# A change to a kernel

A Trainium2 kernel in raw Bass. Each change is traced through the code before it is run; then its result is given, and at the end why.

## The inputs

From the reference program:

~~~python
kernel_name = 'mk_seq_preln_d1_jaxref_r8_66da82'
_drawn_inputs = setup_inputs
def setup_inputs(seed: int=0):
    np.random.seed(seed)
    _w = jnp.asarray
    def _L0_attn_setup():
        import jax, jax.numpy as jnp
        import numpy as np
        key = jax.random.key(seed)
        ks = jax.random.split(key, 6)
        Bsz, S, H, N = (4, 512, 128, 32)
        return {'x': jax.random.normal(ks[0], (Bsz, S, H), jnp.float32), 'A': jax.random.normal(ks[1], (N, N), jnp.float32) * 0.01, 'Bm': jax.random.normal(ks[2], (N, N), jnp.float32) * 0.01, 'C': jax.random.normal(ks[3], (H, N), jnp.float32) * 0.01, 'D': jnp.full((H,), 0.01, jnp.float32), 'W_in': jax.random.normal(ks[4], (N, H), jnp.float32) / np.sqrt(H).astype(np.float32), 'b_in': jnp.zeros((N,), jnp.float32)}
    _L0_attn_in = _L0_attn_setup()
    def _L0_ffn_setup():
        import jax, jax.numpy as jnp
        import numpy as np
        D_MODEL = 128
        NUM_EXPERTS = 8
        HIDDEN = 512
        TOP_K = 2
        key = jax.random.key(seed)
        ks = jax.random.split(key, 6)
        x = jax.random.normal(ks[0], (2, 128, D_MODEL), dtype=jnp.float32)
        gate_w = jax.random.normal(ks[1], (NUM_EXPERTS, D_MODEL), dtype=jnp.float32) * (1.0 / np.sqrt(D_MODEL))
        w1 = jax.random.normal(ks[2], (NUM_EXPERTS, HIDDEN, D_MODEL), dtype=jnp.float32) * (1.0 / np.sqrt(D_MODEL))
        b1 = jax.random.normal(ks[3], (NUM_EXPERTS, HIDDEN), dtype=jnp.float32) * 0.01
        w2 = jax.random.normal(ks[4], (NUM_EXPERTS, D_MODEL, HIDDEN), dtype=jnp.float32) * (1.0 / np.sqrt(HIDDEN))
        b2 = jax.random.normal(ks[5], (NUM_EXPERTS, D_MODEL), dtype=jnp.float32) * 0.01
        return {'x': x, 'gate_w': gate_w, 'w1': w1, 'b1': b1, 'w2': w2, 'b2': b2}
    _L0_ffn_in = _L0_ffn_setup()
    _d = {'L0_attn_x': _L0_attn_in['x'], 'L0_attn_A': _L0_attn_in['A'], 'L0_attn_Bm': _L0_attn_in['Bm'], 'L0_attn_C': _L0_attn_in['C'], 'L0_attn_D': _L0_attn_in['D'], 'L0_attn_W_in': _L0_attn_in['W_in'], 'L0_attn_b_in': _L0_attn_in['b_in'], 'L0_ffn_gate_w': _L0_ffn_in['gate_w'], 'L0_ffn_w1': _L0_ffn_in['w1'], 'L0_ffn_b1': _L0_ffn_in['b1'], 'L0_ffn_w2': _L0_ffn_in['w2'], 'L0_ffn_b2': _L0_ffn_in['b2']}
    _x0 = _d['L0_attn_x']
    _d['L0_attn_x'] = jax.random.normal(jax.random.fold_in(jax.random.key(seed), 1), (16, 256, 128), dtype=_x0.dtype)
    del _x0
    return _d
def setup_inputs(seed=0):
    import zlib
    import numpy as np
    out = dict(_drawn_inputs(seed))
    spreads = {'L0_attn_D': (0.009999999776482582, 0.6), 'L0_attn_b_in': (0.0, 0.8)}
    factors = {'L0_attn_A': 8.0,
     'L0_attn_Bm': 3.528,
     'L0_attn_C': 3.329,
     'L0_attn_W_in': 3.179,
     'L0_ffn_b1': 8.0,
     'L0_ffn_b2': 8.0}
    for name, (base, spread) in spreads.items():
        noise = np.random.default_rng([zlib.crc32(name.encode()), seed]).standard_normal(out[name].shape)
        drawn = base * np.exp(spread * noise) if base else spread * noise
        out[name] = jnp.asarray(drawn.astype(out[name].dtype))
    for name, factor in factors.items():
        out[name] = (out[name] * factor).astype(out[name].dtype)
    return out
~~~

## The kernel

This version passes the check below. Lines that stand in the diff are not repeated here, as marked.

~~~python
import concourse.bass as bass
from concourse import mybir
from contextlib import ExitStack
FP32 = mybir.dt.float32
ALU = mybir.AluOpType
ACT = mybir.ActivationFunctionType
AX = mybir.AxisListType
P = 128
D = 128
N = 32
J = 4
TILES = 8
COLS = TILES * J
SEQ_CHUNKS = 64
SEQS = 2
G = 4
GT = TILES // G
DOUBLINGS = 6
E = 8
# ... lines 20 to 26 stand in the diff
            return ctx.enter_context(nc.sbuf_tensor(name, shape, dt))
        def sem(name):
            return ctx.enter_context(nc.semaphore(name))
        bank = [ctx.enter_context(nc.psum_tensor(f"bank{k}", [P, 512], FP32)) for k in range(8)]
        x_sb = sb("x_sb", [P, TILES, J, D])
        A_sb = sb("A_sb", [N, N])
        AT_sb = sb("AT_sb", [N, N])
        BmT_sb = sb("BmT_sb", [N, N])
        Bm_sb = sb("Bm_sb", [N, N])
        CT_sb = sb("CT_sb", [N, D])
        Win_sb = sb("Win_sb", [N, D])
# ... lines 38 to 50 stand in the diff
        sq = sb("sq", [N, DOUBLINGS, 2, N])
        sqrep = sb("sqrep", [N, DOUBLINGS, G, N])
        bd = sb("bd", [P, DOUBLINGS, P])
        Gst = sb("Gst", [D, (2 * J - 1) * N])
        Msum = sb("Msum", [N, J, N])
        v0 = sb("v0", [N, 1])
        BA = sb("BA", [N, P])
        hbias = sb("hbias", [P, 1])
        bdC = sb("bdC", [P, J, D])
        Rc = sb("Rc", [P, J, D])
        stats = sb("stats", [P, COLS, 6])
        mean = sb("mean", [P, COLS])
        var = sb("var", [P, COLS])
# ... lines 64 to 87 stand in the diff
        s_v = sem("s_v")
        s_a = sem("s_a")
        s_set = sem("s_set")
        s_st = sem("s_st")
        s_var = sem("s_var")
        s_sd = sem("s_sd")
        s_xh = sem("s_xh")
        s_T = sem("s_T")
        s_xhT = sem("s_xhT")
        s_H = sem("s_H")
        s_hloc = sem("s_hloc")
        s_e = sem("s_e")
        s_sc = sem("s_sc")
        s_car = sem("s_car")
        s_y = sem("s_y")
        s_x2 = sem("s_x2")
        s_xd = sem("s_xd")
        s_T2 = sem("s_T2")
        s_xhT2 = sem("s_xhT2")
# ... lines 107 to 152 stand in the diff
                    pool.wait_ge(s_x[h], 16)
# ... lines 154 to 166 stand in the diff
                act.wait_ge(s_var, layer + 1)
                nc.scalar.activation(sd[:, :], var[:, :], ACT.Sqrt).then_inc(s_sd, 1)
            root(0)
            with act.Fori(0, TILES) as i:
                act.wait_ge(s_T, i + 1)
                nc.scalar.activation(xhT[:, i, :, :], bank[0][:, :], ACT.Identity).then_inc(s_xhT, 1)
                act.wait_ge(s_H, i + 1)
                nc.scalar.activation(hloc[:, i, :], bank[1][:, 0:P], ACT.Identity,
                                     bias=hbias[:, :]).then_inc(s_hloc, 1)
            root(1)
            with act.Fori(0, TILES) as i:
# ... lines 178 to 196 stand in the diff
            def link(ins):
                chain[0] += 1
                ins.then_inc(s_v, 1)
                dve.wait_ge(s_v, chain[0])
            nc.vector.memset(Gst[:], 0.0)
            nc.vector.memset(bd[:], 0.0)
            link(nc.vector.memset(ebuf[:], 0.0))
            dve.wait_ge(s_small, 16 * SMALL)
            dve.wait_ge(s_pool, 3)
            nc.vector.tensor_copy(Apow[:, 0, :], ident[0:N, 0:N])
            nc.vector.tensor_copy(ATpow[:, 0, :], ident[0:N, 0:N])
            nc.vector.tensor_copy(Apow[:, 1, :], A_sb[:, :])
            nc.vector.tensor_copy(ATpow[:, 1, :], AT_sb[:, :]).then_inc(s_set, 1)
            S = bank[7]
            dve.wait_ge(s_pe, 1)
            nc.vector.tensor_copy(v0[:, :], bank[5][0:N, 0:1])
            for k in range(2, J + 1):
                dve.wait_ge(s_pe, k)
                nc.vector.tensor_copy(Apow[:, k, :], S[0:N, 0:N])
                nc.vector.tensor_copy(ATpow[:, k, :], S[0:N, N:2 * N]).then_inc(s_set, 1)
            link(nc.vector.tensor_copy(sq[:, 0, :, :].rearrange("n a m -> n (a m)"), S[0:N, 0:2 * N]))
            for k in range(J + 1):
                nc.vector.tensor_copy(ATrep[:, k, :, :], ATpow[:, k, :].unsqueeze(1).to_broadcast([N, G, N]))
            nc.vector.tensor_copy(Msum[:, 0, :], Apow[:, 0, :])
            link(nc.vector.tensor_tensor(Msum[:, 1, :], Apow[:, 0, :], Apow[:, 1, :], ALU.add))
            link(nc.vector.tensor_tensor(Msum[:, 2, :], Msum[:, 1, :], Apow[:, 2, :], ALU.add))
            nc.vector.tensor_tensor(Msum[:, 3, :], Msum[:, 2, :], Apow[:, 3, :], ALU.add).then_inc(s_set, 1)
            for k in range(DOUBLINGS):
                nc.vector.tensor_copy(sqrep[:, k, :, :],
                                      sq[:, k, 1, :].unsqueeze(1).to_broadcast([N, G, N])).then_inc(s_set, 1)
                dve.wait_ge(s_pe, J + 1 + k)
                if k < DOUBLINGS - 1:
                    nc.vector.tensor_copy(sq[:, k + 1, :, :].rearrange("n a m -> n (a m)"), S[0:N, 0:2 * N])
                for g in range(G):
                    last = nc.vector.tensor_copy(bd[N * g:N * g + N, k, N * g:N * g + N],
                                                 S[N * g:N * g + N, 2 * N:3 * N])
                if k < DOUBLINGS - 1:
                    link(last)
                else:
                    last.then_inc(s_set, 1)
            dve.wait_ge(s_pe, J + 1 + DOUBLINGS)
            nc.vector.tensor_copy(BA[:, :], S[0:N, 0:P]).then_inc(s_set, 1)
            dve.wait_ge(s_pe, J + 2 + DOUBLINGS)
            nc.vector.tensor_copy(Gst[:, (J - 1) * N:(2 * J - 1) * N], S[:, 0:J * N])
            nc.vector.tensor_copy(hbias[:, :], S[:, J * N:J * N + 1]).then_inc(s_set, 1)
            dve.wait_ge(s_pe, J + 3 + DOUBLINGS)
            nc.vector.tensor_copy(Rc[:, :, :].rearrange("n j d -> n (j d)"), bank[6][:, :]).then_inc(s_set, 1)
            def statistics(i, src):
                for j in range(J):
                    last = nc.vector.bn_stats(stats[:, bass.ds(J * i + j, 1), :].rearrange("p a s -> p (a s)"),
                                              src[:, i, j, :])
                last.then_inc(s_st, 1)
            def moments(layer):
                dve.wait_ge(s_st, TILES * (layer + 1))
                nc.vector.tensor_tensor(mean[:, :], stats[:, :, 1], stats[:, :, 4], ALU.add)
                nc.vector.tensor_tensor(tn[:, :], stats[:, :, 1], stats[:, :, 4], ALU.subtract)
                link(nc.vector.tensor_tensor(var[:, :], stats[:, :, 2], stats[:, :, 5], ALU.add))
                nc.vector.tensor_scalar(mean[:, :], mean[:, :], 0.5, None, ALU.mult)
                link(nc.vector.tensor_tensor(tn[:, :], tn[:, :], tn[:, :], ALU.mult))
                link(nc.vector.tensor_scalar(tn[:, :], tn[:, :], 0.25, EPS, ALU.mult, ALU.add))
                nc.vector.scalar_tensor_tensor(var[:, :], var[:, :], 1.0 / D, tn[:, :],
                                               ALU.mult, ALU.add).then_inc(s_var, 1)
                dve.wait_ge(s_sd, layer + 1)
                link(nc.vector.reciprocal(rs[:, :], sd[:, :]))
                link(nc.vector.tensor_tensor(tn[:, :], rs[:, :], rs[:, :], ALU.mult))
                link(nc.vector.tensor_tensor(tn[:, :], tn[:, :], var[:, :], ALU.mult))
                link(nc.vector.tensor_scalar(tn[:, :], tn[:, :], -0.5, 1.5, ALU.mult, ALU.add))
# ... lines 264 to 270 stand in the diff
            for h in range(2):
                dve.wait_ge(s_x[h], 16)
            with dve.Fori(0, TILES) as i:
                statistics(i, x_sb)
            moments(0)
            with dve.Fori(0, TILES) as i:
                normalise(i, x_sb)
            dve.wait_ge(s_hloc, TILES)
            for g in range(G):
                last = nc.vector.tensor_copy(
                    ebuf[N * g:N * g + N, :, 1:],
                    hloc[P - N:P, GT * g:GT * g + GT, :].rearrange("n t (s c) -> n (t s) c", s=SEQS))
            last.then_inc(s_e, 1)
            for k in range(DOUBLINGS):
                step = 1 << k
                dve.wait_ge(s_sc, k + 1)
                dve.wait_ge(s_e, k + 1)
                nc.vector.tensor_tensor(
                    ebuf[:, :, 1 + step:], ebuf[:, :, 1 + step:],
                    bank[2][:, 0:GT * P].rearrange("n (s c) -> n s c", c=SEQ_CHUNKS)[:, :, 0:SEQ_CHUNKS - step],
                    ALU.add).then_inc(s_e, 1)
            dve.wait_ge(s_e, DOUBLINGS + 1)
            nc.vector.tensor_copy(cbuf[:, :, :].rearrange("n t (s c) -> n (t s) c", s=SEQS),
                                  ebuf[:, :, 0:SEQ_CHUNKS]).then_inc(s_car, 1)
            dve.wait_ge(s_xd, TILES)
            for i in range(TILES):
                dve.wait_ge(s_y, i + 1)
                x_tile = x_sb[:, i, :, :].rearrange("q j d -> q (j d)")
                nc.vector.tensor_tensor(x_tile, x_tile, bank[i % 2][:, :], ALU.add).then_inc(s_x2, 1)
                dve.wait_ge(s_x2, i + 1)
                statistics(i, x_sb)
# ... lines 302 to 348 stand in the diff
            mm = nc.tensor.matmul
            pe.wait_ge(s_small, 16 * SMALL)
            pe.wait_ge(s_pool, 3)
            pe.wait_ge(s_set, 1)
            mm(bank[5][0:N, 0:1], BmT_sb[:, :], bin_sb[:, :], start=True, stop=True).then_inc(s_pe, 1)
            for k in range(2, J + 1):
                pe.wait_ge(s_set, k - 1)
                mm(S[0:N, 0:N], AT_sb[:, :], Apow[:, k - 1, :], start=True, stop=True)
                mm(S[0:N, N:2 * N], A_sb[:, :], ATpow[:, k - 1, :], start=True, stop=True).then_inc(s_pe, 1)
            for k in range(DOUBLINGS):
                pe.wait_ge(s_set, J + 2 + k)
                mm(S[0:N, 0:N], sq[:, k, 1, :], sq[:, k, 0, :], start=True, stop=True)
                mm(S[0:N, N:2 * N], sq[:, k, 0, :], sq[:, k, 1, :], start=True, stop=True)
                mm(S[:, 2 * N:3 * N], sqrep[:, k, :, :].rearrange("n g m -> n (g m)"), ident[0:N, 0:N],
                   start=True, stop=True).then_inc(s_pe, 1)
            base = J + 1 + DOUBLINGS
            pe.wait_ge(s_set, base + 1)
            mm(S[0:N, 0:P], Bm_sb[:, :], Apow[:, 0:J, :].rearrange("n j m -> n (j m)"),
               start=True, stop=True).then_inc(s_pe, 1)
            pe.wait_ge(s_set, base + 2)
            mm(S[:, 0:P], Win_sb[:, :], BA[:, :], start=True, stop=True)
            mm(S[:, P:P + 1], Msum[:, :, :].rearrange("n j m -> n (j m)"), v0[:, :],
               start=True, stop=True).then_inc(s_pe, 1)
            for j in range(J):
                last = mm(bank[6][:, j * D:j * D + D], ATrep[:, j + 1, :, :].rearrange("n g m -> n (g m)"),
                          CT_sb[:, :], start=True, stop=True)
            last.then_inc(s_pe, 1)
            pe.wait_ge(s_set, base + 4)
# ... lines 377 to 383 stand in the diff
                    last = mm(bank[1][:, 0:P], Gst[:, (J - 1 - j) * N:(2 * J - 1 - j) * N], xhT[:, i, j, :],
                              start=(j == 0), stop=(j == J - 1))
                last.then_inc(s_H, 1)
            for k in range(DOUBLINGS):
                pe.wait_ge(s_e, k + 1)
                mm(bank[2][:, 0:GT * P].rearrange("n (s c) -> n s c", c=SEQ_CHUNKS), bd[:, k, :], ebuf[:, :, 1:],
                   start=True, stop=True).then_inc(s_sc, 1)
            pe.wait_ge(s_car, 1)
            for i in range(TILES):
                g = i // GT
                if i >= 2:
                    pe.wait_ge(s_x2, i - 1)
                mm(bank[i % 2][:, :], hloc[:, i, :], bdC[:, :, :].rearrange("n j d -> n (j d)"),
                   start=True, stop=False)
                mm(bank[i % 2][:, :], cbuf[N * g:N * g + N, i % GT, :],
                   Rc[N * g:N * g + N, :, :].rearrange("n j d -> n (j d)"), start=False, stop=True).then_inc(s_y, 1)
            pe.wait_ge(s_x2, TILES)
# ... lines 401 to 440 stand in the diff
    import concourse.bacc as bacc
    from concourse.bass_utils import run_bass_kernel_spmd
    a = [np.asarray(v) for v in (L0_attn_x, L0_attn_A, L0_attn_Bm, L0_attn_C, L0_attn_D, L0_attn_W_in, L0_attn_b_in,
                                 L0_ffn_gate_w, L0_ffn_w1, L0_ffn_b1, L0_ffn_w2, L0_ffn_b2)]
    x, A, Bm, C, Dv, W_in, b_in, gate_w, w1, b1, w2, b2 = a
# ... lines 446 to 462 stand in the diff
~~~

## The check

Each version is built for the chip and then run in the instruction-level simulator with its race detector on. The run must end, and the outputs must be finite and agree with the reference within bounds. A version can fail by a data race, a semaphore race, a deadlock, NaN or inf, wrong values, a read of memory that it has not written, or a refusal by the build. The simulator fills memory that was never written with NaN and refuses most reads of bytes that still belong to an earlier tile.

## Change 1, to the kernel above

~~~diff
--- before.py
+++ after.py
@@ -20,7 +20,21 @@
 HID = 512
 HC = HID // P
 EPS = 1e-5
-def build(nc, x, A, AT, BmT, Bm, CT, Dv, W_in, b_in, gateT, w1T, b1, w2T, b2, out):
+TOKENS = TILES * J * P
+TOP = 2
+B = 2 * P
+UB = B // P
+NB = (TOP * TOKENS + E * (B - 1)) // B
+NU = NB * UB
+ROW = D + E
+WST = HID + HC * D + HC + 1
+RING = 4
+LOOPED = (NB - RING + 1) // RING * RING
+HALF = TOKENS // 2
+FP16 = mybir.dt.float16
+BF16 = mybir.dt.bfloat16
+I32 = mybir.dt.int32
+def build(nc, x, A, AT, BmT, Bm, CT, Dv, W_in, b_in, gateT, wall, xg, out):
     ctx = ExitStack()
     with ctx:
         def sb(name, shape, dt=FP32):
@@ -38,13 +52,19 @@
         bin_sb = sb("bin_sb", [N, 1])
         Dbc = sb("Dbc", [P, D])
         gateT_sb = sb("gateT_sb", [D, E])
-        w1_sb = sb("w1_sb", [D, E, HID])
-        b1_sb = sb("b1_sb", [P, E * HC])
-        w2_sb = sb("w2_sb", [P, E, HC, D])
-        b2_sb = sb("b2_sb", [D, E])
+        w_sb = sb("w_sb", [P, E, WST])
         ident = sb("ident", [P, P])
-        esel = sb("esel", [E, E, P])
         eiota = sb("eiota", [P, COLS, E])
+        lower = sb("lower", [P, P], BF16)
+        ones = sb("ones", [P, P], BF16)
+        restart = sb("restart", [P, E, COLS])
+        steps = sb("steps", [P, E, TOKENS // B])
+        biota = sb("biota", [1, NB, E])
+        riota = sb("riota", [P, P], FP16)
+        uiota = sb("uiota", [P, NU], FP16)
+        code = sb("code", [P, TOP * COLS])
+        spare = sb("spare", [P, NB, UB])
+        zrow = sb("zrow", [P, ROW])
         Apow = sb("Apow", [N, J + 1, N])
         ATpow = sb("ATpow", [N, J + 1, N])
         ATrep = sb("ATrep", [N, J + 1, G, N])
@@ -64,24 +84,44 @@
         sd = sb("sd", [P, COLS])
         rs = sb("rs", [P, COLS])
         tn = sb("tn", [P, COLS])
-        xh = sb("xh", [P, TILES, J, D])
+        xh = sb("xh", [P, TILES, J, ROW])
         xhT = sb("xhT", [D, TILES, J, P])
         hloc = sb("hloc", [P, TILES, P])
         ebuf = sb("ebuf", [P, GT * SEQS, SEQ_CHUNKS + 1])
         cbuf = sb("cbuf", [P, GT, P])
         lg = sb("lg", [P, COLS, E])
-        comb = sb("comb", [P, COLS, E])
-        tmp = sb("tmp", [P, 4, COLS, E])
+        ex = sb("ex", [P, COLS, E])
+        pr = sb("pr", [P, COLS, E])
+        oh = sb("oh", [P, TOP, COLS, E])
+        both = sb("both", [P, COLS, E], BF16)
         r1 = sb("r1", [P, 6, COLS])
-        combT = sb("combT", [E, TILES, J * P])
-        hsb = sb("hsb", [P, HC, 512])
-        bcs = sb("bcs", [P, 512])
-        tt = sb("tt", [P, 512])
-        acc = sb("acc", [P, 512])
+        tot = sb("tot", [P, E, COLS])
+        upto = sb("upto", [P, E, COLS])
+        cmp_ = sb("cmp_", [P, E, TOKENS // B])
+        nblk = sb("nblk", [P, E])
+        cum = sb("cum", [P, E])
+        first = sb("first", [P, E])
+        bcmp = sb("bcmp", [1, NB, E])
+        bexp = sb("bexp", [1, NB])
+        bexp_i = sb("bexp_i", [1, NB], I32)
+        slot = sb("slot", [P, TOP * COLS])
+        slot_i = sb("slot_i", [P, 3, TOP * COLS], I32)
+        s_in = sb("s_in", [P, 2, TOP * COLS])
+        R = sb("R", [P, TOP * COLS, P], FP16)
+        O = sb("O", [P, TOP * COLS, NU], FP16)
+        dc = sb("dc", [P, 2, NU])
+        idx = sb("idx", [P, NU], I32)
+        ring_i = sb("ring_i", [P, RING * UB], I32)
+        xr = sb("xr", [P, RING, UB, ROW])
+        xgT = sb("xgT", [D, 2, B])
+        wst = sb("wst", [P, 2, WST])
+        hsb = sb("hsb", [P, HC, B])
+        yT = sb("yT", [D, B])
+        ys = sb("ys", [P, 2, UB, D])
         s_small = sem("s_small")
         s_x = [sem(f"s_x{i}") for i in range(2)]
-        s_w1 = sem("s_w1")
-        s_w2 = sem("s_w2")
+        s_w = sem("s_w")
+        s_const = sem("s_const")
         s_id = sem("s_id")
         s_pool = sem("s_pool")
         s_pe = sem("s_pe")
@@ -107,46 +147,85 @@
         s_g = sem("s_g")
         s_exp = sem("s_exp")
         s_lgm = sem("s_lgm")
-        s_cT = sem("s_cT")
-        s_cTs = sem("s_cTs")
+        s_zero = sem("s_zero")
+        s_both = sem("s_both")
+        s_rank = sem("s_rank")
+        s_share = sem("s_share")
+        s_res = sem("s_res")
+        s_rows = sem("s_rows")
+        s_RO = sem("s_RO")
+        s_idx = sem("s_idx")
+        s_be = sem("s_be")
+        s_ring = sem("s_ring")
+        s_gat = [sem(f"s_gat{k}") for k in range(RING)]
+        s_tx = sem("s_tx")
+        s_xgT = sem("s_xgT")
+        s_wst = sem("s_wst")
         s_up = sem("s_up")
         s_h = sem("s_h")
-        s_bc = sem("s_bc")
-        s_bcs = sem("s_bcs")
         s_dn = sem("s_dn")
-        s_free = sem("s_free")
-        s_add = sem("s_add")
-        s_oT = sem("s_oT")
-        s_yo = sem("s_yo")
-        s_out = sem("s_out")
+        s_yT = sem("s_yT")
+        s_ot = sem("s_ot")
+        s_ys = sem("s_ys")
+        s_sca = [sem(f"s_sca{k}") for k in range(2)]
         block = ctx.enter_context(nc.Block())
         x_v = x.rearrange("(i q j) d -> i q (j d)", q=P, j=J)
-        out_v = out.rearrange("(i q j) d -> i q (j d)", q=P, j=J)
-        SMALL = 11 + G
+        out_v = out[0:TOKENS, :].rearrange("(i q j) d -> i q (j d)", q=P, j=J)
+        xg_v = xg[0:TOKENS, :].rearrange("(i q j) w -> i q j w", q=P, j=J)
+        CONSTS = 3 + 6 + 2 * TOP + 2
+        SMALL = 9 + G
+        def scattered(turn, k):
+            return 16 * UB * (turn * (RING // 2) + k // 2 + 2)
         @block.sync
         def _(sp):
             for h in range(2):
                 sp.dma_start(x_sb[:, 4 * h:4 * h + 4, :, :].rearrange("q i j d -> q i (j d)"),
                              x_v[4 * h:4 * h + 4].rearrange("i q n -> q i n")).then_inc(s_x[h], 16)
-            sp.dma_start(w1_sb[:, :, :], w1T).then_inc(s_w1, 16)
-            sp.dma_start(w2_sb[:, :, :, :], w2T).then_inc(s_w2, 16)
+            sp.dma_start(w_sb[:, :, :], wall).then_inc(s_w, 16)
             with sp.Fori(0, TILES) as i:
-                sp.wait_ge(s_yo, i + 1)
+                sp.wait_ge(s_x2, i + 1)
                 sp.dma_start(out_v[bass.ds(i, 1)].rearrange("a q n -> q (a n)"),
-                             x_sb[:, bass.ds(i, 1), :, :].rearrange("q a j d -> q (a j d)")).then_inc(s_out, 16)
-            sp.wait_ge(s_out, 16 * TILES)
+                             x_sb[:, bass.ds(i, 1), :, :].rearrange("q a j d -> q (a j d)")).then_inc(s_res, 16)
+            with sp.Fori(0, TILES) as i:
+                sp.wait_ge(s_xh, TILES + i + 1)
+                sp.dma_start(xg_v[bass.ds(i, 1), :, :, 0:D].rearrange("a q j d -> q (a j) d"),
+                             xh[:, bass.ds(i, 1), :, 0:D].rearrange("q a j d -> q (a j) d")).then_inc(s_rows, 16)
+            sp.wait_ge(s_share, 1)
+            for i in range(TILES):
+                sp.dma_start(xg_v[i, :, :, D:ROW], xh[:, i, :, D:ROW]).then_inc(s_rows, 16)
         @block.gpsimd
         def _(pool):
             nc.gpsimd.memset(ident[:], 0.0).then_inc(s_id, 1)
-            nc.gpsimd.memset(esel[:], 1.0).then_inc(s_id, 1)
             nc.gpsimd.memset(bdC[:], 0.0).then_inc(s_id, 1)
-            pool.wait_ge(s_id, 3)
+            pool.wait_ge(s_id, 2)
             nc.gpsimd.affine_select(out=ident[:], in_=ident[:], compare_op=ALU.not_equal, fill=1.0, base=0,
                                     pattern=[[-1, P]], channel_multiplier=1).then_inc(s_pool, 1)
-            nc.gpsimd.affine_select(out=esel[:], in_=esel[:], compare_op=ALU.is_equal, fill=0.0, base=0,
-                                    pattern=[[-1, E], [0, P]], channel_multiplier=1).then_inc(s_pool, 1)
-            nc.gpsimd.iota(eiota[:], [[0, COLS], [-1, E]], base=E, channel_multiplier=0,
-                           allow_small_or_imprecise_dtypes=True).then_inc(s_pool, 1)
+            nc.gpsimd.memset(zrow[:], 0.0).then_inc(s_zero, 1)
+            pool.wait_ge(s_zero, 1)
+            for u in range(UB):
+                past = TOKENS + P * u
+                nc.gpsimd.dma_start(out[past:past + P, :], zrow[:, 0:D]).then_inc(s_sca[0], 16)
+                nc.gpsimd.dma_start(xg[past:past + P, :], zrow[:, :]).then_inc(s_sca[1], 16)
+            nc.gpsimd.memset(ones[:], 1.0).then_inc(s_const, 1)
+            nc.gpsimd.memset(lower[:], 1.0).then_inc(s_const, 1)
+            nc.gpsimd.memset(restart[:], 1.0).then_inc(s_const, 1)
+            def count(dst, pattern, base=0, q=0):
+                nc.gpsimd.iota(dst, pattern, base=base, channel_multiplier=q,
+                               allow_small_or_imprecise_dtypes=True).then_inc(s_const, 1)
+            count(eiota[:], [[0, COLS], [-1, E]], base=E)
+            count(steps[:], [[0, E], [B, TOKENS // B]])
+            count(biota[:], [[1, NB], [0, E]])
+            count(riota[:], [[1, P]])
+            count(uiota[:], [[1, NU]])
+            for m in range(2 * TOP):
+                count(code[:, m * COLS // 2:(m + 1) * COLS // 2], [[J * P, TILES // 2], [1, J]],
+                      base=1 if m % 2 else -HALF, q=J)
+            count(spare[:], [[0, NB], [P, UB]], base=TOKENS - HALF, q=1)
+            pool.wait_ge(s_const, 3)
+            nc.gpsimd.affine_select(out=lower[:], in_=lower[:], compare_op=ALU.is_gt, fill=0.0, base=0,
+                                    pattern=[[1, P]], channel_multiplier=-1).then_inc(s_const, 1)
+            nc.gpsimd.affine_select(out=restart[:], in_=restart[:], compare_op=ALU.not_equal, fill=0.0, base=0,
+                                    pattern=[[0, E], [1, COLS]], channel_multiplier=0).then_inc(s_const, 1)
             pool.wait_ge(s_small, 16 * SMALL)
             with pool.Fori(0, TILES) as i:
                 for h in range(2):
@@ -154,13 +233,43 @@
                 pool.wait_ge(s_xh, i + 1)
                 nc.gpsimd.tensor_tensor(x_sb[:, i, :, :], x_sb[:, i, :, :],
                                         Dbc[:, :].unsqueeze(1).to_broadcast([P, J, D]), ALU.add).then_inc(s_xd, 1)
+            def gather(turn, k):
+                pool.wait_ge(s_ring, RING * turn + k + 1)
+                pool.wait_ge(s_rows, 16 * 2 * TILES)
+                for u in range(UB):
+                    nc.gpsimd.indirect_dma_start(
+                        out=xr[:, k, u, :], out_offset=None, in_=xg,
+                        in_offset=bass.IndirectOffsetOnAxis(ap=ring_i[:, UB * k + u:UB * k + u + 1], axis=0),
+                    ).then_inc(s_gat[k], 16)
+            def scatter(turn, k):
+                pool.wait_ge(s_ys, RING * turn + k + 1)
+                pool.wait_ge(s_sca[(k + 1) % 2], scattered(turn, k - 1))
+                pool.wait_ge(s_res, 16 * TILES)
+                for u in range(UB):
+                    nc.gpsimd.indirect_dma_start(
+                        out=out, in_=ys[:, k % 2, u, :], in_offset=None, compute_op=ALU.add,
+                        out_offset=bass.IndirectOffsetOnAxis(ap=ring_i[:, UB * k + u:UB * k + u + 1], axis=0),
+                    ).then_inc(s_sca[k % 2], 16)
+            pool.wait_ge(s_sca[1], 16 * UB)
+            for b in range(RING - 1):
+                gather(0, b)
+            with pool.Fori(0, LOOPED // RING) as turn:
+                for k in range(RING):
+                    gather(turn + (k + RING - 1) // RING, (k + RING - 1) % RING)
+                    scatter(turn, k)
+            for b in range(LOOPED, NB):
+                if b + RING - 1 < NB:
+                    gather((b + RING - 1) // RING, (b + RING - 1) % RING)
+                scatter(b // RING, b % RING)
+            for b in (NB - 2, NB - 1):
+                pool.wait_ge(s_sca[b % 2], scattered(b // RING, b % RING))
         @block.scalar
         def _(act):
             for dst, src in ((A_sb, A), (AT_sb, AT), (BmT_sb, BmT), (Bm_sb, Bm), (CT_sb, CT), (Win_sb, W_in),
-                             (bin_sb, b_in), (gateT_sb, gateT), (b1_sb, b1), (b2_sb, b2)):
+                             (bin_sb, b_in), (gateT_sb, gateT)):
                 act.dma_start(dst[:, :], src).then_inc(s_small, 16)
             act.dma_start(Dbc[:, :], Dv.rearrange("(a d) -> a d", a=1).to_broadcast([P, D])).then_inc(s_small, 16)
-            act.wait_ge(s_id, 3)
+            act.wait_ge(s_id, 2)
             for g in range(G):
                 act.dma_start(bdC[N * g:N * g + N, g, :], CT).then_inc(s_small, 16)
             def root(layer):
@@ -178,19 +287,34 @@
                 act.wait_ge(s_T2, i + 1)
                 nc.scalar.activation(xhT[:, i, :, :], bank[0][:, :], ACT.Identity).then_inc(s_xhT2, 1)
             act.wait_ge(s_lgm, 1)
-            nc.scalar.activation(tmp[:, 1, :, :], tmp[:, 0, :, :], ACT.Exp).then_inc(s_exp, 1)
-            with act.Fori(0, TILES) as i:
-                act.wait_ge(s_cT, i + 1)
-                nc.scalar.activation(combT[:, i, :], bank[0][0:E, :], ACT.Identity).then_inc(s_cTs, 1)
-            with act.Fori(0, TILES) as i:
-                for e in range(E):
-                    act.wait_ge(s_bc, E * i + e + 1)
-                    act.wait_ge(s_free, E * i + e + 1)
-                    nc.scalar.activation(bcs[:, :], bank[4][:, :], ACT.Identity).then_inc(s_bcs, 1)
-                    for c in range(HC):
-                        act.wait_ge(s_up, HC * (E * i + e) + c + 1)
-                        nc.scalar.activation(hsb[:, c, :], bank[c][:, :], ACT.Relu,
-                                             bias=b1_sb[:, HC * e + c:HC * e + c + 1]).then_inc(s_h, 1)
+            nc.scalar.activation(ex[:, :, :], lg[:, :, :], ACT.Exp).then_inc(s_exp, 1)
+            def stage(b, k):
+                e = nc.scalar.value_load(bexp_i[0:1, bass.ds(b, 1)], min_val=0, max_val=E - 1)
+                nc.scalar.activation(wst[:, k % 2, :], w_sb[:, bass.ds(e, 1), :].rearrange("p a n -> p (a n)"),
+                                     ACT.Identity).then_inc(s_wst, 1)
+            def hidden(b, k):
+                for c in range(HC):
+                    act.wait_ge(s_up, HC * b + c + 1)
+                    nc.scalar.activation(hsb[:, c, :], bank[c][:, 0:B], ACT.Relu,
+                                         bias=wst[:, k % 2, WST - 1 - HC + c:WST - HC + c]).then_inc(s_h, 1)
+            act.wait_ge(s_w, 16)
+            act.wait_ge(s_be, 1)
+            stage(0, 0)
+            stage(1, 1)
+            act.wait_ge(s_wst, 2)
+            hidden(0, 0)
+            with act.Fori(0, LOOPED // RING) as turn:
+                for k in range(RING):
+                    b = RING * turn + k
+                    hidden(b + 1, k + 1)
+                    stage(b + 2, k)
+                    act.wait_ge(s_wst, b + 3)
+            for b in range(LOOPED, NB):
+                if b + 1 < NB:
+                    hidden(b + 1, b + 1)
+                if b + 2 < NB:
+                    stage(b + 2, b)
+                    act.wait_ge(s_wst, b + 3)
         @block.vector
         def _(dve):
             chain = [0]
@@ -264,7 +388,7 @@
                 link(nc.vector.tensor_tensor(rs[:, :], rs[:, :], tn[:, :], ALU.mult))
             def normalise(i, src):
                 for j in range(J):
-                    last = nc.vector.tensor_scalar(xh[:, i, j, :], src[:, i, j, :],
+                    last = nc.vector.tensor_scalar(xh[:, i, j, 0:D], src[:, i, j, :],
                                                    mean[:, bass.ds(J * i + j, 1)], rs[:, bass.ds(J * i + j, 1)],
                                                    ALU.subtract, ALU.mult)
                 last.then_inc(s_xh, 1)
@@ -302,47 +426,115 @@
             moments(1)
             with dve.Fori(0, TILES) as i:
                 normalise(i, x_sb)
+            dve.wait_ge(s_const, CONSTS)
             dve.wait_ge(s_g, 1)
-            l, ex, pr, oh = tmp[:, 0, :, :], tmp[:, 1, :, :], tmp[:, 2, :, :], tmp[:, 3, :, :]
-            def wide(a):
-                return a.unsqueeze(2).to_broadcast([P, COLS, E])
+            def wide(a, n=E):
+                return a.unsqueeze(2).to_broadcast([P, a.shape[1], n])
             G3 = bank[5][:, 0:COLS * E].rearrange("p (t e) -> p t e", e=E)
-            link(nc.vector.tensor_copy(lg[:, :, :], G3))
-            link(nc.vector.tensor_reduce(r1[:, 0, :], lg[:, :, :], AX.X, ALU.max))
-            nc.vector.tensor_tensor(l, lg[:, :, :], wide(r1[:, 0, :]), ALU.subtract).then_inc(s_lgm, 1)
+            link(nc.vector.tensor_reduce(r1[:, 0, :], G3, AX.X, ALU.max))
+            nc.vector.tensor_tensor(lg[:, :, :], G3, wide(r1[:, 0, :]), ALU.subtract).then_inc(s_lgm, 1)
             dve.wait_ge(s_lgm, 1)
-            link(nc.vector.scalar_tensor_tensor(pr, l, 0.0, eiota[:, :, :], ALU.is_equal, ALU.mult))
-            link(nc.vector.tensor_reduce(r1[:, 1, :], pr, AX.X, ALU.max))
-            link(nc.vector.tensor_tensor(oh, eiota[:, :, :], wide(r1[:, 1, :]), ALU.is_equal))
-            link(nc.vector.scalar_tensor_tensor(pr, oh, -3e38, l, ALU.mult, ALU.add))
-            link(nc.vector.tensor_reduce(r1[:, 2, :], pr, AX.X, ALU.max))
-            link(nc.vector.tensor_tensor(pr, pr, wide(r1[:, 2, :]), ALU.is_equal))
-            link(nc.vector.tensor_tensor(pr, pr, eiota[:, :, :], ALU.mult))
-            link(nc.vector.tensor_reduce(r1[:, 3, :], pr, AX.X, ALU.max))
-            link(nc.vector.tensor_tensor(pr, eiota[:, :, :], wide(r1[:, 3, :]), ALU.is_equal))
-            link(nc.vector.tensor_tensor(oh, oh, pr, ALU.add))
+            link(nc.vector.scalar_tensor_tensor(pr[:, :, :], lg[:, :, :], 0.0, eiota[:, :, :],
+                                                ALU.is_equal, ALU.mult))
+            link(nc.vector.tensor_reduce(r1[:, 1, :], pr[:, :, :], AX.X, ALU.max))
+            link(nc.vector.tensor_tensor(oh[:, 0, :, :], eiota[:, :, :], wide(r1[:, 1, :]), ALU.is_equal))
+            link(nc.vector.scalar_tensor_tensor(pr[:, :, :], oh[:, 0, :, :], -3e38, lg[:, :, :], ALU.mult, ALU.add))
+            link(nc.vector.tensor_reduce(r1[:, 2, :], pr[:, :, :], AX.X, ALU.max))
+            link(nc.vector.tensor_tensor(pr[:, :, :], pr[:, :, :], wide(r1[:, 2, :]), ALU.is_equal))
+            link(nc.vector.tensor_tensor(pr[:, :, :], pr[:, :, :], eiota[:, :, :], ALU.mult))
+            link(nc.vector.tensor_reduce(r1[:, 3, :], pr[:, :, :], AX.X, ALU.max))
+            link(nc.vector.tensor_tensor(oh[:, 1, :, :], eiota[:, :, :], wide(r1[:, 3, :]), ALU.is_equal))
+            nc.vector.tensor_tensor(both[:, :, :], oh[:, 0, :, :], oh[:, 1, :, :], ALU.add).then_inc(s_both, 1)
             dve.wait_ge(s_exp, 1)
-            link(nc.vector.tensor_reduce(r1[:, 4, :], ex, AX.X, ALU.add))
+            link(nc.vector.tensor_reduce(r1[:, 4, :], ex[:, :, :], AX.X, ALU.add))
             link(nc.vector.reciprocal(r1[:, 4, :], r1[:, 4, :]))
-            link(nc.vector.tensor_tensor(pr, ex, wide(r1[:, 4, :]), ALU.mult))
-            link(nc.vector.tensor_tensor(pr, pr, oh, ALU.mult))
-            link(nc.vector.tensor_reduce(r1[:, 4, :], pr, AX.X, ALU.add))
+            dve.wait_ge(s_both, 1)
+            link(nc.vector.tensor_tensor(pr[:, :, :], ex[:, :, :], wide(r1[:, 4, :]), ALU.mult))
+            link(nc.vector.tensor_tensor(pr[:, :, :], pr[:, :, :], both[:, :, :], ALU.mult))
+            link(nc.vector.tensor_reduce(r1[:, 4, :], pr[:, :, :], AX.X, ALU.add))
             link(nc.vector.reciprocal(r1[:, 4, :], r1[:, 4, :]))
-            nc.vector.tensor_tensor(comb[:, :, :], pr, wide(r1[:, 4, :]), ALU.mult).then_inc(s_free, 1)
-            with dve.Fori(0, TILES) as i:
-                for e in range(E):
-                    if e >= 2:
-                        dve.wait_ge(s_add, (E - 1) * i + e - 1)
-                    dve.wait_ge(s_bcs, E * i + e + 1)
-                    dve.wait_ge(s_dn, E * i + e + 1)
-                    nc.vector.scalar_tensor_tensor((tt if e else acc)[:, :], bank[5][:, :], b2_sb[:, e:e + 1],
-                                                   bcs[:, :], ALU.add, ALU.mult).then_inc(s_free, 1)
-                    if e:
-                        dve.wait_ge(s_free, E * i + e + 2)
-                        nc.vector.tensor_tensor(acc[:, :], acc[:, :], tt[:, :], ALU.add).then_inc(s_add, 1)
-                dve.wait_ge(s_oT, i + 1)
-                x_tile = x_sb[:, bass.ds(i, 1), :, :].rearrange("q a j d -> q (a j d)")
-                nc.vector.tensor_tensor(x_tile, x_tile, bank[6][:, :], ALU.add).then_inc(s_yo, 1)
+            nc.vector.tensor_tensor(xh[:, :, :, D:ROW].rearrange("q i j e -> q (i j) e"), pr[:, :, :],
+                                    wide(r1[:, 4, :]), ALU.mult).then_inc(s_share, 1)
+            dve.wait_ge(s_rank, 1)
+            link(nc.vector.tensor_copy(tot[:, :, :], bank[7][:, 0:COLS * E].rearrange("p (t e) -> p e t", e=E)))
+            link(nc.vector.tensor_tensor_scan(upto[:, :, :].rearrange("p e t -> p (e t)"),
+                                              restart[:, :, :].rearrange("p e t -> p (e t)"),
+                                              tot[:, :, :].rearrange("p e t -> p (e t)"), 0.0, ALU.mult, ALU.add))
+            nc.vector.tensor_tensor(tot[:, :, :], upto[:, :, :], tot[:, :, :], ALU.subtract)
+            link(nc.vector.tensor_tensor(cmp_[:, :, :], wide(upto[:, :, COLS - 1], TOKENS // B), steps[:, :, :],
+                                         ALU.is_gt))
+            link(nc.vector.tensor_reduce(nblk[:, :], cmp_[:, :, :], AX.X, ALU.add))
+            link(nc.vector.tensor_tensor_scan(cum[:, :], ones[:, 0:E], nblk[:, :], 0.0, ALU.mult, ALU.add))
+            link(nc.vector.tensor_tensor(first[:, :], cum[:, :], nblk[:, :], ALU.subtract))
+            nc.vector.tensor_tensor(bcmp[:, :, :], biota[:, :, :], cum[0:1, :].unsqueeze(1).to_broadcast([1, NB, E]),
+                                    ALU.is_ge)
+            link(nc.vector.scalar_tensor_tensor(tot[:, :, :], wide(first[:, :], COLS), float(B), tot[:, :, :],
+                                                ALU.mult, ALU.add))
+            link(nc.vector.tensor_reduce(bexp[:, :], bcmp[:, :, :], AX.X, ALU.add))
+            nc.vector.tensor_scalar(bexp_i[:, :], bexp[:, :], float(E - 1), None, ALU.min).then_inc(s_be, 1)
+            link(nc.vector.tensor_tensor(lg[:, :, :], bank[6][:, 0:COLS * E].rearrange("p (t e) -> p t e", e=E),
+                                         tot[:, :, :].rearrange("p e t -> p t e"), ALU.add))
+            for k in range(TOP):
+                link(nc.vector.tensor_tensor(oh[:, k, :, :], oh[:, k, :, :], lg[:, :, :], ALU.mult))
+            link(nc.vector.tensor_reduce(slot[:, :], oh[:, :, :, :].rearrange("p k t e -> p (k t) e"), AX.X, ALU.add))
+            link(nc.vector.tensor_copy(slot_i[:, 0, :], slot[:, :]))
+            nc.vector.tensor_scalar(slot_i[:, 1, :], slot_i[:, 0, :], P - 1, None, ALU.bitwise_and)
+            link(nc.vector.tensor_scalar(slot_i[:, 2, :], slot_i[:, 0, :], P.bit_length() - 1, None,
+                                         ALU.logical_shift_right))
+            link(nc.vector.tensor_copy(s_in[:, :, :], slot_i[:, 1:3, :]))
+            with dve.Fori(0, TOP * COLS // 8) as t:
+                for m in range(8):
+                    n = 8 * t + m
+                    nc.vector.tensor_scalar(R[:, bass.ds(n, 1), :].rearrange("p a r -> p (a r)"), riota[:, :],
+                                            s_in[:, 0, bass.ds(n, 1)], None, ALU.is_equal)
+                    last = nc.vector.tensor_scalar(O[:, bass.ds(n, 1), :].rearrange("p a u -> p (a u)"), uiota[:, :],
+                                                   s_in[:, 1, bass.ds(n, 1)], code[:, bass.ds(n, 1)],
+                                                   ALU.is_equal, ALU.mult)
+                last.then_inc(s_RO, 1)
+            dve.wait_ge(s_idx, 1)
+            a = bank[4][:, 0:NU]
+            nc.vector.scalar_tensor_tensor(dc[:, 1, :], a, 0.0, spare[:, :, :].rearrange("p b u -> p (b u)"),
+                                           ALU.is_equal, ALU.mult)
+            link(nc.vector.tensor_scalar(dc[:, 0, :], a, 0.0, -1.0, ALU.is_gt, ALU.mult))
+            link(nc.vector.scalar_tensor_tensor(dc[:, 0, :], a, float(HALF), dc[:, 0, :], ALU.add, ALU.add))
+            link(nc.vector.tensor_tensor(idx[:, :], dc[:, 0, :], dc[:, 1, :], ALU.add))
+            def ring(b, k):
+                nc.vector.tensor_copy(ring_i[:, UB * k:UB * k + UB], idx[:, bass.ds(UB * b, UB)]).then_inc(s_ring, 1)
+            def rows_in(b, k):
+                dve.wait_ge(s_tx, b + 1)
+                nc.vector.tensor_copy(xgT[:, k % 2, :], bank[6][:, 0:B]).then_inc(s_xgT, 1)
+            def rows_out(turn, k):
+                b = RING * turn + k
+                dve.wait_ge(s_dn, b + 1)
+                nc.vector.tensor_scalar(yT[:, :], bank[4][:, 0:B], wst[:, k % 2, WST - 1:WST], None,
+                                        ALU.add).then_inc(s_yT, 1)
+                e = nc.vector.value_load(bexp_i[0:1, bass.ds(b, 1)], min_val=0, max_val=E - 1)
+                dve.wait_ge(s_ot, b + 1)
+                dve.wait_ge(s_sca[k % 2], scattered(turn, k - 2))
+                for u in range(UB):
+                    last = nc.vector.tensor_scalar(ys[:, k % 2, u, :], bank[5][:, u * P:u * P + P],
+                                                   xr[:, k, u, bass.ds(e + D, 1)], None, ALU.mult)
+                last.then_inc(s_ys, 1)
+            for b in range(RING - 1):
+                ring(b, b)
+            dve.wait_ge(s_wst, 2)
+            rows_in(0, 0)
+            rows_in(1, 1)
+            with dve.Fori(0, LOOPED // RING) as turn:
+                for k in range(RING):
+                    b = RING * turn + k
+                    rows_out(turn, k)
+                    rows_in(b + 2, k)
+                    dve.wait_ge(s_sca[(k + 1) % 2], scattered(turn, k - 1))
+                    ring(b + RING - 1, (k + RING - 1) % RING)
+            for b in range(LOOPED, NB):
+                turn, k = b // RING, b % RING
+                rows_out(turn, k)
+                if b + 2 < NB:
+                    rows_in(b + 2, k)
+                if b + RING - 1 < NB:
+                    dve.wait_ge(s_sca[(k + 1) % 2], scattered(turn, k - 1))
+                    ring(b + RING - 1, (k + RING - 1) % RING)
         @block.tensor
         def _(pe):
             S = bank[7]
@@ -377,7 +569,7 @@
             for i in range(TILES):
                 pe.wait_ge(s_xh, i + 1)
                 for j in range(J):
-                    last = nc.tensor.transpose(bank[0][:, j * P:j * P + P], xh[:, i, j, :], ident[:, :])
+                    last = nc.tensor.transpose(bank[0][:, j * P:j * P + P], xh[:, i, j, 0:D], ident[:, :])
                 last.then_inc(s_T, 1)
                 pe.wait_ge(s_xhT, i + 1)
                 for j in range(J):
@@ -401,40 +593,65 @@
             for i in range(TILES):
                 pe.wait_ge(s_xh, TILES + i + 1)
                 for j in range(J):
-                    last = nc.tensor.transpose(bank[0][:, j * P:j * P + P], xh[:, i, j, :], ident[:, :])
+                    last = nc.tensor.transpose(bank[0][:, j * P:j * P + P], xh[:, i, j, 0:D], ident[:, :])
                 last.then_inc(s_T2, 1)
                 pe.wait_ge(s_xhT2, i + 1)
                 for j in range(J):
                     c = (J * i + j) * E
                     last = mm(bank[5][:, c:c + E], xhT[:, i, j, :], gateT_sb[:, :], start=True, stop=True)
             last.then_inc(s_g, 1)
-            pe.wait_ge(s_free, 1)
-            for i in range(TILES):
-                if i:
-                    pe.wait_ge(s_cTs, i)
-                for j in range(J):
-                    last = nc.tensor.transpose(bank[0][0:E, j * P:j * P + P], comb[:, J * i + j, :], ident[:, :])
-                last.then_inc(s_cT, 1)
-            pe.wait_ge(s_cTs, TILES)
-            pe.wait_ge(s_w1, 16)
-            pe.wait_ge(s_w2, 16)
-            with pe.Fori(0, TILES) as i:
-                for e in range(E):
-                    mm(bank[4][:, :], esel[:, e, :], combT[:, bass.ds(i, 1), :].rearrange("e a n -> e (a n)"),
-                       start=True, stop=True).then_inc(s_bc, 1)
-                    for c in range(HC):
-                        mm(bank[c][:, :], w1_sb[:, e, c * P:c * P + P],
-                           xhT[:, bass.ds(i, 1), :, :].rearrange("d a j q -> d (a j q)"),
-                           start=True, stop=True).then_inc(s_up, 1)
-                    pe.wait_ge(s_free, E * i + e + 1)
-                    for c in range(HC):
-                        pe.wait_ge(s_h, HC * (E * i + e) + c + 1)
-                        last = mm(bank[5][:, :], w2_sb[:, e, c, :], hsb[:, c, :], start=(c == 0), stop=(c == HC - 1))
-                    last.then_inc(s_dn, 1)
-                pe.wait_ge(s_add, (E - 1) * i + E - 1)
-                for j in range(J):
-                    last = nc.tensor.transpose(bank[6][:, j * P:j * P + P], acc[:, j * P:j * P + P], ident[:, :])
-                last.then_inc(s_oT, 1)
+            pe.wait_ge(s_const, CONSTS)
+            pe.wait_ge(s_both, 1)
+            mm(bank[6][:, 0:COLS * E], lower[:, :], both[:, :, :].rearrange("p t e -> p (t e)"), start=True, stop=True)
+            mm(bank[7][:, 0:COLS * E], ones[:, :], both[:, :, :].rearrange("p t e -> p (t e)"),
+               start=True, stop=True).then_inc(s_rank, 1)
+            for n in range(TOP * COLS):
+                if n % 8 == 0:
+                    pe.wait_ge(s_RO, n // 8 + 1)
+                last = mm(bank[4][:, 0:NU], R[:, n, :], O[:, n, :], start=(n == 0), stop=(n == TOP * COLS - 1))
+            last.then_inc(s_idx, 1)
+            def rows_in(turn, k):
+                pe.wait_ge(s_gat[k], 16 * UB * (turn + 1))
+                for u in range(UB):
+                    last = nc.tensor.transpose(bank[6][:, u * P:u * P + P], xr[:, k, u, 0:D], ident[:, :])
+                last.then_inc(s_tx, 1)
+            def up(b, k):
+                pe.wait_ge(s_wst, b + 1)
+                pe.wait_ge(s_xgT, b + 1)
+                for c in range(HC):
+                    mm(bank[c][:, 0:B], wst[:, k % 2, c * P:c * P + P], xgT[:, k % 2, :],
+                       start=True, stop=True).then_inc(s_up, 1)
+            def down(b, k):
+                for c in range(HC):
+                    pe.wait_ge(s_h, HC * b + c + 1)
+                    last = mm(bank[4][:, 0:B], wst[:, k % 2, HID + c * D:HID + c * D + D], hsb[:, c, :],
+                              start=(c == 0), stop=(c == HC - 1))
+                last.then_inc(s_dn, 1)
+            def rows_out(b):
+                pe.wait_ge(s_yT, b + 1)
+                for u in range(UB):
+                    last = nc.tensor.transpose(bank[5][:, u * P:u * P + P], yT[:, u * P:u * P + P], ident[:, :])
+                last.then_inc(s_ot, 1)
+            rows_in(0, 0)
+            pe.wait_ge(s_xgT, 1)
+            rows_in(0, 1)
+            up(0, 0)
+            down(0, 0)
+            with pe.Fori(0, LOOPED // RING) as turn:
+                for k in range(RING):
+                    b = RING * turn + k
+                    up(b + 1, k + 1)
+                    rows_out(b)
+                    rows_in(turn + (k + 2) // RING, (k + 2) % RING)
+                    down(b + 1, k + 1)
+            for b in range(LOOPED, NB):
+                if b + 1 < NB:
+                    up(b + 1, b + 1)
+                rows_out(b)
+                if b + 2 < NB:
+                    rows_in((b + 2) // RING, (b + 2) % RING)
+                if b + 1 < NB:
+                    down(b + 1, b + 1)
 def kernel(L0_attn_x, L0_attn_A, L0_attn_Bm, L0_attn_C, L0_attn_D, L0_attn_W_in, L0_attn_b_in,
            L0_ffn_gate_w, L0_ffn_w1, L0_ffn_b1, L0_ffn_w2, L0_ffn_b2):
     import numpy as np
@@ -446,17 +663,17 @@
     laid = {
         "x": x.reshape(TILES * J * P, D), "A": A, "AT": A.T, "BmT": Bm.T, "Bm": Bm, "CT": C.T, "Dv": Dv,
         "W_in": W_in, "b_in": b_in.reshape(N, 1), "gateT": gate_w.T,
-        "w1T": w1.transpose(2, 0, 1),
-        "b1": b1.reshape(E, HC, P).transpose(2, 0, 1).reshape(P, E * HC),
-        "w2T": w2.transpose(0, 2, 1).reshape(E, HC, P, D).transpose(2, 0, 1, 3),
-        "b2": b2.T,
+        "wall": np.concatenate([w1.transpose(2, 0, 1),
+                                w2.transpose(0, 2, 1).reshape(E, HC, P, D).transpose(2, 0, 1, 3).reshape(P, E, HC * D),
+                                b1.reshape(E, HC, P).transpose(2, 0, 1), b2.T.reshape(D, E, 1)], axis=2),
     }
     laid = {k: np.ascontiguousarray(v) for k, v in laid.items()}
     nc = bacc.Bacc("TRN2", target_bir_lowering=False, num_devices=1)
     args = [nc.dram_tensor(k, v.shape, mybir.dt.float32, kind="ExternalInput").ap() for k, v in laid.items()]
     by = dict(zip(laid, args))
-    out = nc.dram_tensor("out", (TILES * J * P, D), mybir.dt.float32, kind="ExternalOutput").ap()
+    out = nc.dram_tensor("out", (TOKENS + B, D), mybir.dt.float32, kind="ExternalOutput").ap()
+    xg = nc.dram_tensor("xg", (TOKENS + B, ROW), mybir.dt.float32, kind="Internal").ap()
     build(nc, by["x"], by["A"], by["AT"], by["BmT"], by["Bm"], by["CT"], by["Dv"], by["W_in"], by["b_in"],
-          by["gateT"], by["w1T"], by["b1"], by["w2T"], by["b2"], out)
+          by["gateT"], by["wall"], xg, out)
     r = run_bass_kernel_spmd(nc, [laid], core_ids=[0])
-    return r.results[0]["out"].reshape(x.shape)
+    return r.results[0]["out"][0:TOKENS].reshape(x.shape)
~~~

### Trace

1. Hunks in order.
 - Constants: TOKENS 4096, B 256, UB 2, NB = (8192 + 2040)//256 = 39, NU 78, ROW 136, WST 1029, RING 4, LOOPED 36. `build` takes `wall` and `xg`.
 - Buffers: `w_sb` replaces w1/b1/w2/b2; `esel`, `comb`, `tmp` and `combT` go; routing tables, `R`, `O`, `ring_i`, `xr`, `wst`, `ys` and others come.
 - Semaphores: `s_const`, `s_zero`, `s_both`, `s_rank`, `s_gat[4]`, `s_sca[2]` and others come; `s_free`, `s_add`, `s_bc` and others go.
 - sync: `out` is written with the residual, and `xg` with rows and shares.
 - gpsimd setup: memsets, iotas and selects counted on `s_const`; `s_id` now gets 2.
 - gpsimd tail: gathers and scatter-adds.
 - scalar: `s_id` wait 2, SMALL = 9 + G, `stage` and `hidden`.
 - vector: `xh[..., 0:D]`, routing, ring, `rows_in`, `rows_out`.
 - tensor: rank matmuls (banks 6, 7), index matmuls (bank 4), then the expert loop.
 - host: `wall`, padded `out`, DRAM `xg`.

2. Space. `w_sb` is 8*1029*4 = 32928 bytes per partition, `xh` 17408, `R` 16384, `O` 9984, `wst` 8232, `xhT` and `x_sb` 16384 each. With all the rest the sum is about 178000 bytes. The Trainium skill's SBUF page gives about 208 KiB usable, so there is room.

3. Startup DMA counts. The scalar list has 8 entries, plus `Dbc`, plus G = 4 `bdC` copies: 13. SMALL = 9 + 4 = 13, which matches `wait_ge(s_small, 16 * SMALL)`. The `bdC` copies wait for `s_id` 2; `ident` and `bdC` memsets give exactly 2.

4. `s_const`. Three memsets, then `eiota`, `steps`, `biota`, `riota`, `uiota`, four `code` pieces and `spare` (10), then two selects: 15. CONSTS = 3 + 6 + 4 + 2 = 15. The waits for CONSTS are met.

5. `s_pool`: does the removal of `esel` leave its count intact? Before, three instructions carried `then_inc(s_pool, 1)`: the selects on `ident` and `esel`, and the iota of `eiota`. After, the `ident` select keeps its increment. The `esel` select is deleted. The iota of `eiota` now goes through `count`, which ends in `then_inc(s_const, 1)`. The rest of the gpsimd block, read to its end, increments `s_zero`, `s_sca`, `s_const`, `s_xd` and `s_gat`. The final value of `s_pool` is therefore 1.

6. Who waits on it? The vector block has, after `link(nc.vector.memset(ebuf[:], 0.0))`, the lines `dve.wait_ge(s_small, 16 * SMALL)` and `dve.wait_ge(s_pool, 3)`. The tensor block opens with `pe.wait_ge(s_small, 16 * SMALL)` and `pe.wait_ge(s_pool, 3)`. Could a hunk alter either? The vector hunks are the one ending at `chain = [0]`, then the one around `normalise`, then the one after `moments(1)`. The tensor hunks start at the first layer's transposes. Neither wait is in any hunk, so both still ask for 3. Could another engine raise `s_pool`? No printed line or hunk on sync, scalar, vector or tensor does so.

7. Following the stop. VectorE passes `s_small` at 208, then waits for 3 with `s_pool` at 1. TensorE does the same. GpSimd issues its constants, passes `s_small`, enters its first Fori trip and waits for `s_xh` 1, which VectorE would raise in `normalise`. ScalarE waits for `s_var` 1 in `root(0)`, again from VectorE. Sync loads `x_sb` and `w_sb`, then waits for `s_x2` 1. All five are stopped, with no outstanding instruction able to advance a semaphore to release them.

8. Routing arithmetic, briefly. `code` spans -2048..-1 and 1..2048, exact in FP16; zero marks an unused slot, which `spare` sends to rows 4096..4351. The bound of 39 blocks holds. `scattered(0, -1)` = 32 and `scattered(0, 0)` = 64 agree with two initial DMAs and two scatter DMAs on each parity. Tail: the last gather, b = 38, is issued in the loop at b = 35.

9. Bank reuse in the expert loop. `up(b + 1)` overwrites banks 0..3 after `down(b)` waited for every `s_h` of block b. Bank 4 is rewritten by `down(b + 1)` after `rows_out(b)` waited for `s_yT`. Bank 6 is rewritten by `rows_in` of block b + 2 after `up(b + 1)` waited for `s_xgT` b + 2. These hold.

10. `wst` reuse: is VectorE's bias read ordered before ScalarE's rewrite? For b = 0, `rows_out(0, 0)` waits for `s_dn` 1 and reads `wst[:, 0, 1028]`. ScalarE runs `hidden(1, 1)` and then `stage(2, 0)`, which writes `wst[:, 0, :]`. `hidden(1, 1)` needs `s_up` 5..8; TensorE's `up(1, 1)` comes after `down(0, 0)` but needs only `s_wst` 2 and `s_xgT` 2, and VectorE gave the latter before its bias read. TensorE's wait for `s_yT` 1 is later, in `rows_out(0)`. ScalarE waits on nothing that follows the bias read, so these two accesses are unordered. That is a data race in the text, but it lies far past the waits of step 6.

11. Weighing. The shortfall in `s_pool` (1 delivered, 3 asked) is certain on every schedule and met in the setup, before any routing or expert block runs. The `wst` race would be reached only in the expert loop, which never starts. The forecast is a deadlock, with VectorE and TensorE held at `wait_ge(s_pool, 3)`.

Verdict before the run: it deadlocks (chance of passing: 2 in 100).

### Result

The version deadlocked.

~~~text
DeadlockException: Deadlock detected!
simulate(): machine quiescent with 18 timeline(s) still parked — deadlock:
  core 0 I-1704: parked on SemWait { wait: SyncWait { sync_type: semaphore, id: 106, ant_name: Some("s_pool"), wait_mode: sem_ge_imm, wait_value: Some(3), wait_reg: None }, receive_overhead_ns: 12 }
  core 0 I-2246: parked on SemWait { wait: SyncWait { sync_type: semaphore, id: 123, ant_name: Some("s_x2"), wait_mode: sem_ge_reg, wait_value: None, wait_reg: Some("SP_tmp_60") }, receive_overhead_ns: 0 }
  core 0 I-2249: parked on SemWait { wait: SyncWait { sync_type: semaphore, id: 114, ant_name: Some("s_xh"), wait_mode: sem_ge_reg, wait_value: None, wait_reg: Some("Pool_tmp_144") }, receive_overhead_ns: 8 }
  core 0 I-336: parked on SemWait { wait: SyncWait { sync_type: semaphore, id: 112, ant_name: Some("s_var"), wait_mode: sem_ge_imm, wait_value: Some(1), wait_reg: None }, receive_overhead_ns: 8 }
  core 0 I-638: parked on SemWait { wait: SyncWait { sync_type: semaphore, id: 106, ant_name: Some("s_pool"), wait_mode: sem_ge_imm, wait_value: Some(3), wait_reg: None }, receive_overhead_ns: 7 }
[cut]
~~~

## Trying a fix

Steps 5 to 7 found this: I-1704 and I-638 are the two parked `s_pool` waits for 3 against one increment. The repair lowers both. Step 10's unordered `wst` accesses would show next, so `stage` must also wait for `s_yT`. The message is cut after five waits.

~~~diff
--- before.py
+++ after.py
@@ -308,4 +308,5 @@
                     b = RING * turn + k
                     hidden(b + 1, k + 1)
+                    act.wait_ge(s_yT, b + 1)
                     stage(b + 2, k)
                     act.wait_ge(s_wst, b + 3)
@@ -314,4 +315,5 @@
                     hidden(b + 1, b + 1)
                 if b + 2 < NB:
+                    act.wait_ge(s_yT, b + 1)
                     stage(b + 2, b)
                     act.wait_ge(s_wst, b + 3)
@@ -327,5 +329,5 @@
             link(nc.vector.memset(ebuf[:], 0.0))
             dve.wait_ge(s_small, 16 * SMALL)
-            dve.wait_ge(s_pool, 3)
+            dve.wait_ge(s_pool, 1)
             nc.vector.tensor_copy(Apow[:, 0, :], ident[0:N, 0:N])
             nc.vector.tensor_copy(ATpow[:, 0, :], ident[0:N, 0:N])
@@ -541,5 +543,5 @@
             mm = nc.tensor.matmul
             pe.wait_ge(s_small, 16 * SMALL)
-            pe.wait_ge(s_pool, 3)
+            pe.wait_ge(s_pool, 1)
             pe.wait_ge(s_set, 1)
             mm(bank[5][0:N, 0:1], BmT_sb[:, :], bin_sb[:, :], start=True, stop=True).then_inc(s_pe, 1)
~~~

One `s_pool` increment covers `ident`; `eiota` is covered by the `CONSTS` wait. The `s_yT` wait puts block b's bias read before `stage(b + 2)`. It closes no cycle: that read needs `down(b)`, fed by `hidden(b)`, which ScalarE has already run. Buffer reuse and counts in the expert loop otherwise agree. The remaining risk is the untested routing, indirect DMAs and race tracking behind the old stop. Chance of passing: 83 in 100.

The patched version passed the check.

The run confirms that one `s_pool` increment is enough and that the added `s_yT` waits close no cycle; the patched version was not run on a chip. The patch cures the fault. The `s_yT` waits put ScalarE's rewrite of a `wst` half after VectorE's bias read from that half. The rewrite already came after `down(b)`, because `hidden(b + 1, ...)` waits for the `s_up` increments of `up(b + 1)`, which TensorE runs after `down(b)`. No run tested the two `s_pool` hunks without the two `s_yT` hunks, so "would show next" is reasoned, not shown.

## Why change 1 failed

The rule comes from the code and the message: a `sem_ge` wait whose value exceeds all the increments issued is never met. Before the change, the `esel` select and the `eiota` iota supplied the other two increments. A count of one still covers `ident`. A chip would hang too (not run): the Trainium skill's page on debugging hangs lists unsatisfiable semaphore waits as a cause.

The trace in hindsight. The forecast of a deadlock was right. Steps 5 and 6 decided it, and step 7's chain matches the printed parks on `s_x2`, `s_xh` and `s_var`. The first run could not test step 10, since the expert loop never started. The patched version orders those accesses with `act.wait_ge(s_yT, b + 1)` before each `stage(b + 2, ...)` in the loop and its tail; the bias read itself raises `s_yT`.

To carry over. When a change deletes an instruction or routes it through a helper that signals another semaphore, recount the increments of the old semaphore and compare the total with every wait on it, including waits that the diff leaves alone.
